# A change to a kernel

A Trainium2 kernel in raw Bass. Each change is traced through the code before it is run; then its result is given, and at the end why.

## The inputs

From the reference program:

~~~python
kernel_name = 'mk_gnn_preln_d2_gnn_r8_3df9b3'
~~~

The reference program's inputs, by name, type and shape:

~~~text
x: float32 [6250, 128]
src: int32 [106250]
dst: int32 [106250]
edge_attr_128: float32 [106250, 128]
L0_gnn_W_l1: float32 [128, 128]
L0_gnn_b_l1: float32 [128]
L0_gnn_W_r1: float32 [128, 128]
L0_gnn_W_l2: float32 [128, 128]
L0_gnn_b_l2: float32 [128]
L0_gnn_W_r2: float32 [128, 128]
L0_gnn_W_l3: float32 [128, 128]
L0_gnn_b_l3: float32 [128]
L0_gnn_W_r3: float32 [128, 128]
L1_gnn_mw1: float32 [256, 128]
L1_gnn_mb1: float32 [128]
L1_gnn_uw1: float32 [256, 128]
L1_gnn_ub1: float32 [128]
L1_gnn_uw2: float32 [128, 128]
L1_gnn_ub2: float32 [128]
~~~

## The kernel

This version passes the check below. Parts that the changes do not touch are left out, as marked.

~~~python
from contextlib import ExitStack
import concourse.bass as bass
from concourse import mybir
F32 = mybir.dt.float32
BF16 = mybir.dt.bfloat16
F16 = mybir.dt.float16
I32 = mybir.dt.int32
U32 = mybir.dt.uint32
ALU = mybir.AluOpType
ACT = mybir.ActivationFunctionType
AX_X = mybir.AxisListType.X
P = 128
N = 6250
D = 128
E = 106250
EPS = 1e-5
NTILE = -(-N // P)
NP = NTILE * P
JC = 4
CH = JC * P
NCH = -(-NTILE // JC)
JL = NTILE - (NCH - 1) * JC
BT = 3
W = 31
NT = -(-E // (P * BT)) * BT
NB = NT // BT
EP = NT * P
PAD_DST = 8191
HOTS = 4
HALF = 2 * BT
NHALF = -(-NT // HALF)
CW = 10
GT = 12
G = 100
RG = 5
NR = 9
R0 = 7
NG = NR * RG
NC = NG * GT
SPLIT = R0 * RG * GT
KW = NTILE * CW
KEYS = KW + NTILE
KS = KEYS + KEYS % 2
LB = 6
NPAIR = 4
NBANK = 3
FAR = 1.0e6
PIECE = [10, 10, 10, 10, 9]
NPIECE = len(PIECE)
RING = 2
DB = 4
DEGREE_AT = [12, 26, 40]
ADD_AT = [2, 4, 6, 8, 10]
NA = NP + G
assert sum(PIECE) == NTILE and KW <= 512 and RG * G <= 512 and NC * P <= E and GT % BT == 0 and GT % LB == 0
assert len(DEGREE_AT) * DB == GT and len(ADD_AT) == RG and ADD_AT[-1] < DEGREE_AT[0] and PAD_DST >= NP + W
ROUNDS = [R0, NR, NR, 0]
ROUNDS_BEFORE = [sum(ROUNDS[:l]) for l in range(4)]
FIRST = [r * RG * GT // BT for r in ROUNDS]
BLOCKS = [NB - f for f in FIRST]
BLOCKS_BEFORE = [sum(BLOCKS[:l]) for l in range(5)]
STEPS = [r * NTILE for r in ROUNDS]
LEAD, STEP_NUM, STEP_DEN = 90, 2, 5
BLOCK_FROM, BLOCK_NUM, BLOCK_DEN, BLOCK_TAIL = 13, 22, 5, 4
def steps_done(l, i):
    if l > 0:
        return i + 1
    counting = max(0, min(i, NC - 1) - LEAD + 1) * STEP_NUM // STEP_DEN
    return min(STEPS[0], counting + max(0, i - NC + 1))
def block_tick(l, n):
    if l > 0:
        return (n + 2) * STEPS[l] // (BLOCKS[l] + 1) - 1
    i = BLOCK_FROM + n * BLOCK_NUM // BLOCK_DEN
    in_count = (NC - BLOCK_FROM) * BLOCK_DEN // BLOCK_NUM
    return i if n < in_count else NC + BLOCK_TAIL * (n - in_count + 1)
TICKS = [NC + STEPS[0] - steps_done(0, NC - 1), STEPS[1], STEPS[2], 0]
assert all(block_tick(l, BLOCKS[l] - 1) < TICKS[l] and steps_done(l, TICKS[l] - 1) == STEPS[l] for l in range(3))
def ticks(l):
    n = 0
    for i in range(TICKS[l]):
        n0 = n
        while n < BLOCKS[l] and block_tick(l, n) <= i:
            n += 1
        yield i, range(n0, n), range(steps_done(l, i - 1) if i else 0, steps_done(l, i))
LAPS = 6
def slot(l, n):
    g = BLOCKS_BEFORE[l] + n
    return g % LAPS, g // LAPS
def after(eng, sem, value):
    if value > 0:
        eng.wait_ge(sem, value)
def staggered(*stages):
    for at in range(NCH + max(lag for lag, _ in stages)):
        for lag, stage in stages:
            if 0 <= at - lag < NCH:
                c = at - lag
                stage(c, c % 2, JC if c < NCH - 1 else JL)
def gnn_kernel(nc, x, src_t, dst_t, dst_first, tile_first, edge_T, WlT, bl, WrT, mw1, mb1, uw1, ub1, uw2, ub2, out):
    with ExitStack() as ctx:
        def sb(name, shape, dt=F32):
            return ctx.enter_context(nc.sbuf_tensor(name, shape, dt))
        def sem(name):
            return ctx.enter_context(nc.semaphore(name))
        bank = [ctx.enter_context(nc.psum_tensor(f"bank{b}", [P, 512], F32)) for b in range(8)]
        table = [nc.dram_tensor(f"table{l}", [NP, D], F32).ap() for l in range(4)]
        counts = nc.dram_tensor("counts", [NG, P, NTILE * G], F16).ap()
        ident = sb("ident", [P, P])
        ones = sb("ones", [P, P])
        ones_h = sb("ones_h", [P, P], BF16)
# ... lines 110 to 135 left out
        onehot = sb("onehot", [P, HOTS, BT, W])
        onehot_h = onehot[:, :, :, :].rearrange("p k t w -> p (k t w)").bitcast(BF16).rearrange(
            "p (k t w h) -> p k t w h", k=HOTS, t=BT, h=2)
        PIECES, PAIRS, LOWS, DEGS = RING * RG * PIECE[0] * G, NPAIR * KS, 2 * LB * P, DB * RG * G
        region = sb("region", [P, PIECES + PAIRS + LOWS + DEGS], BF16)
        ring = region[:, 0:PIECES].bitcast(F16).rearrange("p (q b n) -> p q b n", q=RING, b=RG)
        pairhot = region[:, PIECES:PIECES + PAIRS].rearrange("p (k n) -> p k n", k=NPAIR)
        lowhot = region[:, PIECES + PAIRS:PIECES + PAIRS + LOWS].rearrange("p (k j n) -> p k j n", k=2, j=LB)
        degree_hot = region[:, PIECES + PAIRS + LOWS:].rearrange("p (j b n) -> p j b n", j=DB, b=RG)
        EF, PRE = 2 * HALF * P, 2 * BT * D
        efT = region[:, 0:2 * EF].bitcast(F32).rearrange("p (q n) -> p q n", q=2)
        pre = region[:, 2 * EF:2 * EF + 2 * PRE].bitcast(F32).rearrange("p (q n) -> p q n", q=2)
        msg = region[:, 2 * EF + 2 * PRE:2 * EF + 4 * PRE].bitcast(F32).rearrange("p (q t d) -> p q t d", q=2, t=BT)
        scratch = region[:, :].bitcast(I32)
        wides = [KS, NT, NT, NC, NC, NC + 2, NC, NC, NC, NC, NT, NT]
        iota_i, dst_i, first_i, src_high, src_low, start_i, own_i, carry_i, offset_i, valid_i, outside_i, real_i = (
            scratch[:, sum(wides[:n]):sum(wides[:n + 1])] for n in range(len(wides)))
        start_f, own, carry, offset, valid, outside, real = (
            a.bitcast(F32) for a in (start_i, own_i, carry_i, offset_i, valid_i, outside_i, real_i))
        rest_rows = gath[:, 0:2 * JC, :].rearrange("p (q j) d -> p q j d", q=2)
        dense_sum = sb("dense_sum", [P, RG * G])
        SHARED = 2 * NTILE * G
# ... lines 158 to 173 left out
        const_built = sem("const_built")
        prep = sem("prep")
        PREP_PLACES, PREP_LEFT = 8, 40
        prep_act = sem("prep_act")
        left_sum = sem("left_sum")
        flag_ready = sem("flag_ready")
        gathered = [sem(f"gathered{s}") for s in range(LAPS * BT)]
        onehot_ready = sem("onehot_ready")
        block_summed = sem("block_summed")
        added = sem("added")
        lowhot_ready = sem("lowhot_ready")
        pairhot_ready = sem("pairhot_ready")
        starts_ready = sem("starts_ready")
# ... lines 187 to 190 left out
        counts_in = [sem(f"counts_in{q}") for q in range(RING)]
        piece_used = sem("piece_used")
        degree_hot_ready = sem("degree_hot_ready")
        degree_hot_used = sem("degree_hot_used")
        round_drained = sem("round_drained")
        dense_added = sem("dense_added")
        ef_in = [sem("ef_in0"), sem("ef_in1")]
        edge_mm = sem("edge_mm")
        pre_ready = sem("pre_ready")
        msg_ready = sem("msg_ready")
        acc_zeroed = sem("acc_zeroed")
        degree_zeroed = sem("degree_zeroed")
        out_written = [sem("out_written0"), sem("out_written1")]
# ... lines 204 to 206 left out
        LN = ["stats_ready", "var_ready", "std_ready", "rstd_ready", "y_ready", "hn_ready", "turned", "hT_ready"]
        CONV = ["agg_ready", "z_mm", "z_ready", "turned", "rows_ready", "res_ready"]
        PARTS = ["part0_ready", "part1_ready", "rest_ready", "parts_ready"]
        USED = [LN + PARTS, CONV + PARTS, CONV + PARTS, LN + ["agg_ready", "z_mm", "z_ready", "x1_ready", "hn_turned", "row_mm", "rows_ready", "h_added", "ub2_added"],
                ["z_mm", "z_ready", "row_mm", "rows_ready"]]
        USED[1] = USED[1] + ["sums_done", "degree_ready", "inverse_ready"]
        st = [{n: sem(f"n{k}_{n}") for n in names} for k, names in enumerate(USED)]
        LEFT = ["idx", "gathered", "onehot", "summed", "added"]
        lf = [{n: sem(f"left{l}_{n}") for n in LEFT + (["ef_in", "edge_mm", "pre", "msg"] if l == 3 else [])} for l in range(4)]
        def apart(eng):
            eng.sem_inc(passed, 1)
        def cols(c, n):
            return slice(c * CH, c * CH + n * P)
        def node_rows(t, c, n):
            return t[cols(c, n), :].rearrange("(j p) d -> p j d", p=P)
        def by_tile(b, n):
            return bank[b][:, 0:n * P].rearrange("p (j d) -> p j d", j=n)
        def kept(c, n):
            return acc[:, 1, cols(c, n)].rearrange("p (j d) -> p j d", j=n)
        def kept_rows(c, q, n):
            return kept(c, n)
        def hn_rows(c, q, n):
            return hn[:, q, 0:n]
        def rows_rows(c, q, n):
            return rows[:, q, 0:n]
        def count_bank(t):
            return bank[2 + t % NBANK][:, 0:KW].rearrange("p (h w) -> p h w", h=NTILE)
        def sum_bank(ordinal):
            return bank[6 - ordinal % 2][:, 0:RG * G]
        def piece_slot(l, r, p):
            x = NPIECE * (ROUNDS_BEFORE[l] + r) + p
            return x, x % RING
        block = ctx.enter_context(nc.Block())
        @block.sync
        def _(sp):
            sp.dma_start(dst_i, dst_t).then_inc(edges_in, 16)
# ... lines 243 to 256 left out
            def write_table(l, s, ready, of):
                def stage(c, q, n):
                    sp.wait_ge(s[ready], c + 1)
                    sp.dma_start(node_rows(table[l], c, n), of(c, q, n)).then_inc(table_in[l][q], 16)
                return stage
            staggered((0, write_table(0, st[0], "hn_ready", kept_rows)))
            def load_piece(l, r, p):
                at, w = sum(PIECE[:p]), PIECE[p]
                x, q = piece_slot(l, r, p)
                after(sp, piece_used, x - RING + 1)
                sp.dma_start(ring[:, q, :, 0:w * G],
                             counts[bass.ds(RG * r, RG), :, at * G:(at + w) * G].rearrange("b p n -> p b n")
                             ).then_inc(counts_in[q], 16)
            def load_edges(h):
                w = min(HALF, NT - h * HALF) * P
                after(sp, edge_mm, 2 * (h - 1))
                sp.dma_start(efT[:, h % 2, 0:w], edge_T[:, bass.ds(h * HALF * P, w)]).then_inc(ef_in[h % 2], 16)
            for l in range(4):
                if l < 3:
                    for r in range(ROUNDS[l]):
                        for p in range(NPIECE):
                            if l == 0 and p == 0:
                                groups = RG * (r + 1)
                                for k in range(2):
                                    sp.wait_ge(counts_out[k], 16 * ((groups + 1 - k) // 2))
                            if not (l > 0 and r == 0 and p < RING):
                                load_piece(l, r, p)
                    if l == 0:
                        for k in range(2):
                            sp.wait_ge(counts_out[k], 16 * ((NG + 1 - k) // 2))
                else:
                    for h in range(2, NHALF):
                        load_edges(h)
                sp.wait_ge(flag_ready, 1)
                n_left = sp.value_load(left_flag[0:1, 0:1], min_val=0, max_val=EP)
                with sp.If(n_left > 0):
                    s = lf[l]
                    with sp.Fori(0, NT) as t:
                        sp.wait_ge(s["added"], NCH * t + 1)
                        apart(sp)
                        sp.dma_start(idx_left[:, :], src_t[:, bass.ds(t, 1)],
                                     allow_slow_non_contiguous=True).then_inc(s["idx"], 16)
                        if l == 3:
                            sp.dma_start(ef_left, edge_T[:, bass.ds(t * P, P)]).then_inc(s["ef_in"], 16)
                    sp.wait_ge(s["added"], NCH * NT + 1)
                if l < 2:
                    for p in range(RING):
                        load_piece(l + 1, 0, p)
                elif l == 2:
                    sp.wait_ge(piece_used, NPIECE * ROUNDS_BEFORE[3])
                    for h in range(2):
                        load_edges(h)
                if l < 2:
                    staggered((0, write_table(l + 1, st[l + 1], "rows_ready", rows_rows)))
                elif l == 2:
                    def load_x(c, q, n):
                        after(sp, st[3]["x1_ready"], c - 1)
                        sp.dma_start(xin[:, q, 0:n], node_rows(x, c, n)).then_inc(x_in[q], 16)
                    staggered((9, write_table(3, st[3], "rows_ready", rows_rows)), (0, load_x))
            def write_out(c, q, n):
                sp.wait_ge(st[4]["rows_ready"], c + 1)
                sp.dma_start(node_rows(out, c, n), rows[:, q, 0:n]).then_inc(out_written[q], 16)
            staggered((0, write_out))
# ... lines 320 to 322 left out
        def _(pool):
# ... lines 324 to 332 left out
            def first_rest(s, of, to):
                def stage(c, q, n):
                    pool.wait_ge(s["part0_ready"], c + 1)
                    after(pool, s["parts_ready"], c - 1)
                    after(pool, s["part1_ready"], c - 1)
                    nc.gpsimd.tensor_tensor(to[:, q, 0:n], of(c, q, n), parts[:, 0, c * JC:c * JC + n, :], ALU.subtract).then_inc(s["rest_ready"], 1)
                return stage
            def third_part(s, of):
                def stage(c, q, n):
                    pool.wait_ge(s["part1_ready"], c + 1)
                    nc.gpsimd.tensor_tensor(parts[:, 2, c * JC:c * JC + n, :], of[:, q, 0:n], parts[:, 1, c * JC:c * JC + n, :],
                                            ALU.subtract).then_inc(s["parts_ready"], 1)
                return stage
            def zero(s):
                def stage(c, q, n):
                    pool.wait_ge(s["z_mm"], c + 1)
                    end = NA if c == NCH - 1 else (c + 1) * CH
                    nc.gpsimd.memset(acc[:, 0, c * CH:end], 0.0).then_inc(acc_zeroed, 1)
                return stage
            def add_h(c, q, n):
                pool.wait_ge(st[3]["hn_ready"], c + 1)
                nc.gpsimd.tensor_tensor(kept(c, n), kept(c, n), hn[:, q, 0:n], ALU.add).then_inc(st[3]["h_added"], 1)
            def add_ub2(c, q, n):
                pool.wait_ge(st[3]["h_added"], c + 1)
                nc.gpsimd.tensor_tensor(kept(c, n), kept(c, n), ub2_all[:, :, :].to_broadcast([P, n, D]), ALU.add).then_inc(st[3]["ub2_added"], 1)
            def at_least_one(c, q, n):
                if c == 0:
                    pool.wait_ge(st[1]["sums_done"], 1)
                to = acc[:, 1, cols(c, n)]
                nc.gpsimd.tensor_scalar(to, to, 1.0, None, ALU.max).then_inc(st[1]["degree_ready"], 1)
            pool.wait_ge(edges_in, 64)
            nc.gpsimd.memset(shared[:, :].bitcast(F32), 0.0).then_inc(starts_ready, 1)
            for l in range(4):
# ... lines 366 to 376 left out
                for n in range(BLOCKS[l]):
# ... lines 378 to 382 left out
                    apart(pool)
                    for j in range(BT):
                        t = BT * (FIRST[l] + n) + j
                        pool.indirect_dma_start(
                            out=gath[:, BT * place + j, :], out_offset=None, in_=table[l],
                            in_offset=bass.IndirectOffsetOnAxis(ap=src_sb[:, t:t + 1].bitcast(U32), axis=0),
                        ).then_inc(gathered[BT * place + j], 16)
                pool.wait_ge(flag_ready, 1)
                n_left = pool.value_load(left_flag[0:1, 0:1], min_val=0, max_val=EP)
                with pool.If(n_left > 0):
                    s = lf[l]
                    with pool.Fori(0, NT) as t:
                        pool.wait_ge(s["idx"], 16 * t + 16)
                        apart(pool)
                        pool.indirect_dma_start(
                            out=gath_left, out_offset=None, in_=table[l],
                            in_offset=bass.IndirectOffsetOnAxis(ap=idx_left[:, 0:1].bitcast(U32), axis=0),
                        ).then_inc(s["gathered"], 16)
        @block.scalar
        def _(act):
            act.wait_ge(const_built, 5)
            nc.scalar.copy(iota_h[:, :], iota_i).then_inc(prep_act, 1)
            def deviation(s):
                def stage(c, q, n):
                    act.wait_ge(s["var_ready"], c + 1)
                    nc.scalar.activation(std[:, q, 0:n], meanvar[:, q, 0:n, 1], ACT.Sqrt, bias=eps_col[:, 0:1]).then_inc(s["std_ready"], 1)
                return stage
            def positive(c, q, n):
                act.wait_ge(st[0]["y_ready"], c + 1)
                nc.scalar.activation(kept(c, n), kept(c, n), ACT.Relu).then_inc(st[0]["hn_ready"], 1)
            def features(s, turned, b):
                def stage(c, q, n):
                    act.wait_ge(s[turned], c + 1)
                    nc.scalar.copy(hT[:, cols(c, n)], bank[b + q][:, 0:n * P]).then_inc(s["hT_ready"], 1)
                return stage
            def second_part(s, of):
                def stage(c, q, n):
                    act.wait_ge(s["rest_ready"], c + 1)
                    nc.scalar.copy(parts[:, 1, c * JC:c * JC + n, :], of[:, q, 0:n]).then_inc(s["part1_ready"], 1)
                return stage
            def first_part(c, q, n):
                act.wait_ge(st[0]["hn_ready"], c + 1)
                nc.scalar.copy(parts[:, 0, c * JC:c * JC + n, :], kept(c, n)).then_inc(st[0]["part0_ready"], 1)
# ... lines 426 to 428 left out
            for l in range(4):
                if l == 0:
                    act.wait_ge(prep, PREP_PLACES)
                    act.wait_ge(starts_ready, 1)
                    for t in range(NC):
# ... lines 434 to 438 left out
                        after(act, counts_ready, t)
                        nc.scalar.copy(stage[:, g % 2, :, bass.ds(at, CW)], count_bank(t)).then_inc(counts_ready, 1)
                        if t % GT == GT - 1:
                            act.wait_ge(counts_ready, t + 1)
                            act.dma_start(counts[g], stage[:, g % 2].rearrange("p h w -> p (h w)")).then_inc(counts_out[g % 2], 16)
                elif l == 3:
                    for n in range(NB):
                        act.wait_ge(pre_ready, n + 1)
                        after(act, block_summed, BLOCKS_BEFORE[3] + n - 1)
                        nc.scalar.activation(msg[:, n % 2], pre[:, n % 2].rearrange("p (t d) -> p t d", t=BT),
                                             ACT.Silu).then_inc(msg_ready, 1)
                if l == 3:
                    act.wait_ge(flag_ready, 1)
                    n_left = act.value_load(left_flag[0:1, 0:1], min_val=0, max_val=EP)
                    with act.If(n_left > 0):
                        s = lf[3]
                        with act.Fori(0, NT) as t:
                            act.wait_ge(s["pre"], t + 1)
                            nc.scalar.activation(msg_left, pre_left, ACT.Silu).then_inc(s["msg"], 1)
                elif l < 2:
                    s = st[l + 1]
                    def convolved(c, q, n):
                        act.wait_ge(s["z_mm"], c + 1)
                        to = hT[:, cols(c, n)] if l == 0 else z[:, q, 0:n * P]
                        if l == 1:
                            after(act, s["res_ready"], c - 1)
                        nc.scalar.activation(to, bank[q][:, 0:n * P], ACT.Relu, bias=bcol[:, l:l + 1]).then_inc(s["z_ready"], 1)
                    def by_rows(c, q, n):
                        act.wait_ge(s["turned"], c + 1)
                        after(act, table_in[l + 1][q], 16 * (c // 2))
                        after(act, s["rest_ready"], c - 1)
                        nc.scalar.copy(rows[:, q, 0:n], by_tile(2 + q, n)).then_inc(s["rows_ready"], 1)
                        nc.scalar.copy(parts[:, 0, c * JC:c * JC + n, :], by_tile(2 + q, n)).then_inc(s["part0_ready"], 1)
                    staggered((4, second_part(s, hn)), (2, by_rows), (0, convolved))
                else:
                    s = st[3]
                    def convolved(c, q, n):
                        act.wait_ge(s["z_mm"], c + 1)
                        after(act, s["turned"], c - 1)
                        nc.scalar.activation(z[:, q, 0:n * P], bank[q][:, 0:n * P], ACT.Identity, bias=bcol[:, 2:3]).then_inc(s["z_ready"], 1)
                    def normalised(c, q, n):
                        act.wait_ge(s["y_ready"], c + 1)
                        after(act, s["hn_turned"], c - 1)
                        after(act, s["h_added"], c - 1)
                        for j in range(n):
                            m = nc.scalar.activation(hn[:, q, j, :], kept(c, n)[:, j, :], ACT.Relu, scale=rstd[:, q, j:j + 1], bias=shift[:, q, j:j + 1])
                        m.then_inc(s["hn_ready"], 1)
                    staggered((7, features(s, "hn_turned", 4)), (5, normalised), (4, deviation(s)), (0, convolved))
            s = st[4]
            def updated(c, q, n):
                act.wait_ge(s["z_mm"], c + 1)
                after(act, s["row_mm"], c - 1)
                nc.scalar.activation(z[:, q, 0:n * P], bank[q][:, 0:n * P], ACT.Silu, bias=bcol[:, 3:4]).then_inc(s["z_ready"], 1)
            staggered((0, updated))
        @block.tensor
        def _(pe):
            pe.wait_ge(const_built, 5)
            def turn_rows(s, of, turned, b):
                def stage(c, q, n):
                    pe.wait_ge(s["hn_ready"], c + 1)
                    after(pe, s["hT_ready"], c - 1)
                    for j in range(n):
                        m = nc.tensor.transpose(bank[b + q][:, j * P:(j + 1) * P], of(c, q, n)[:, j, :], ident[:, :])
                    m.then_inc(s[turned], 1)
                return stage
            staggered((0, turn_rows(st[0], kept_rows, "turned", 2)))
            pe.wait_ge(st[0]["hT_ready"], NCH)
            pe.wait_ge(prep, PREP_LEFT)
            nc.tensor.matmul(bank[7][:, 0:1], ones[:, :], left_n[:, :], start=True, stop=True).then_inc(left_sum, 1)
            pe.wait_ge(consts_in, 16 * 11)
            pe.wait_ge(flag_ready, 1)
            def sum_block(l, n, rows_of):
                done = BLOCKS_BEFORE[l] + n
                place, fills = slot(l, n)
                pe.wait_ge(onehot_ready, done + 1)
                after(pe, added, done - 1)
                for j in range(BT):
                    t = BT * place + j
                    if l < 3:
                        pe.wait_ge(gathered[t], 16 * fills + 16)
                    mm = nc.tensor.matmul(bank[n % 2][:, 0:W], rows_of(t, j), onehot[:, n % HOTS, j, :], start=(j == 0), stop=(j == BT - 1))
                if l == 0:
                    for j in range(BT):
                        mm = nc.tensor.matmul(bank[n % 2][:, W:2 * W], ones_h[:, :], onehot_h[:, n % HOTS, j, :, 1], start=(j == 0), stop=(j == BT - 1))
                mm.then_inc(block_summed, 1)
            def low_of(t):
                return lowhot[:, t // LB % 2, t % LB, :]
            def count_tile(t):
                if t % LB == 0:
                    pe.wait_ge(lowhot_ready, t // LB + 1)
                pe.wait_ge(pairhot_ready, t + 1)
                after(pe, counts_ready, t - NBANK + 1)
                mm = nc.tensor.matmul(count_bank(t), low_of(t), pairhot[:, t % NPAIR, 0:KW].rearrange("p (h w) -> p h w", h=NTILE),
                                      start=True, stop=(t == 0))
                if t > 0:
                    mm = nc.tensor.matmul(count_bank(t)[:, :, 0:1], low_of(t - 1),
                                          pairhot[:, (t - 1) % NPAIR, KW:KEYS].rearrange("p (h o) -> p h o", o=1), start=False, stop=True)
                mm.then_inc(tile_counted, 1)
            def dense_step(l, d):
                r, hi = d // NTILE, d % NTILE
                ordinal = ROUNDS_BEFORE[l] + r
                p = hi // PIECE[0]
                h = hi % PIECE[0]
                x, q = piece_slot(l, r, p)
                if h == 0:
                    pe.wait_ge(counts_in[q], 16 * (x // RING + 1))
                if hi == 0:
                    after(pe, round_drained, ordinal - 1)
                if hi % JC == 0 and r == 0:
                    pe.wait_ge(st[l]["parts_ready"], hi // JC + 1)
                for a in range(3):
                    mm = nc.tensor.matmul(sum_bank(ordinal).rearrange("p (b n) -> p b n", b=RG), parts[:, a, hi, :],
                                          ring[:, q, :, h * G:(h + 1) * G],
                                          start=(hi == 0 and a == 0), stop=(hi == NTILE - 1 and a == 2))
                if h == PIECE[p] - 1:
                    mm.then_inc(piece_used, 1)
                if l == 0 and hi in DEGREE_AT:
                    b = DEGREE_AT.index(hi)
                    pe.wait_ge(degree_hot_ready, len(DEGREE_AT) * r + b + 1)
                    if b == 0:
                        after(pe, dense_added, RG * r)
                    for j in range(DB):
                        mm = nc.tensor.matmul(bank[7][:, 0:RG * G], ones_h[:, :], degree_hot[:, j].rearrange("p b n -> p (b n)"),
                                              start=(b == 0 and j == 0), stop=(b == len(DEGREE_AT) - 1 and j == DB - 1))
                    mm.then_inc(degree_hot_used, 1)
            def edge_products(n):
                h = n // 2
                if n % 2 == 0:
                    pe.wait_ge(ef_in[h % 2], 16 * (h // 2) + 16)
                after(pe, pre_ready, n - 1)
                for j in range(BT):
                    t = (n % 2) * BT + j
                    mm = nc.tensor.matmul(bank[4 + n % 2][:, j * D:(j + 1) * D], efT[:, h % 2, t * P:(t + 1) * P],
                                          mw[:, 1, :], start=True, stop=True)
                mm.then_inc(edge_mm, 1)
            for l in range(4):
                for i, blocks, steps in ticks(l):
                    if l == 0 and i < NC:
                        count_tile(i)
                    for n in blocks:
                        sum_block(l, n, lambda t, j: gath[:, t, :])
                    for d in steps:
                        dense_step(l, d)
                if l == 3:
                    edge_products(0)
                    for n in range(NB):
                        if n + 1 < NB:
                            edge_products(n + 1)
                        pe.wait_ge(msg_ready, n + 1)
                        sum_block(3, n, lambda t, j, n=n: msg[:, n % 2, j, :])
                n_left = pe.value_load(left_flag[0:1, 0:1], min_val=0, max_val=EP)
                with pe.If(n_left > 0):
                    s = lf[l]
                    with pe.Fori(0, NT) as t:
                        if l == 3:
                            pe.wait_ge(s["ef_in"], 16 * t + 16)
                            nc.tensor.matmul(bank[5][:, 0:D], ef_left, mw[:, 1, :], start=True, stop=True).then_inc(s["edge_mm"], 1)
                            pe.wait_ge(s["msg"], t + 1)
                        else:
                            pe.wait_ge(s["gathered"], 16 * t + 16)
                        for c in range(NCH):
                            w = min(CH, NP - c * CH)
                            pe.wait_ge(s["onehot"], NCH * t + c + 1)
                            mm = nc.tensor.matmul(bank[4][:, 0:w], gath_left if l < 3 else msg_left, hot_left[:, 0:w],
                                                  start=True, stop=True)
                            if l == 0:
                                mm = nc.tensor.matmul(bank[5][:, 0:w], ones[:, :], hot_left[:, 0:w], start=True, stop=True)
                            mm.then_inc(s["summed"], 1)
                    pe.wait_ge(s["added"], NCH * NT + 1)
                if l == 3:
                    break
                s = st[l + 1]
                def convolve(c, q, n):
                    pe.wait_ge(s["agg_ready"], c + 1)
                    after(pe, s["z_ready"], c - 1)
                    nc.tensor.matmul(bank[q][:, 0:n * P], wl[:, l, :], acc[:, 0, cols(c, n)], start=True, stop=False)
                    nc.tensor.matmul(bank[q][:, 0:n * P], wr[:, l, :], hT[:, cols(c, n)], start=False, stop=True).then_inc(s["z_mm"], 1)
                def turn_features(c, q, n):
                    pe.wait_ge(s["res_ready"] if l == 1 else s["z_ready"], c + 1)
                    after(pe, s["part0_ready"] if l < 2 else s["x1_ready"], c - 1)
                    for j in range(n):
                        of = z[:, q, j * P:(j + 1) * P] if l == 2 else hT[:, c * CH + j * P:c * CH + (j + 1) * P]
                        mm = nc.tensor.transpose(bank[2 + q][:, j * P:(j + 1) * P], of, ident[:, :])
                    mm.then_inc(s["turned"], 1)
                def message_rows(c, q, n):
                    pe.wait_ge(s["hT_ready"], c + 1)
                    after(pe, s["rows_ready"], c - 1)
                    for j in range(n):
                        to = bank[6 + q][:, j * P:(j + 1) * P]
                        mm = nc.tensor.matmul(to, hT[:, c * CH + j * P:c * CH + (j + 1) * P], mw[:, 0, :], start=True, stop=True)
                    mm.then_inc(s["row_mm"], 1)
                if l < 2:
                    staggered((2, turn_features), (0, convolve))
# ... lines 632 to 634 left out
            s = st[4]
            pe.wait_ge(added, BLOCKS_BEFORE[4])
            def update(c, q, n):
                after(pe, s["z_ready"], c - 1)
                nc.tensor.matmul(bank[q][:, 0:n * P], uw[:, 0, :], hT[:, cols(c, n)], start=True, stop=False)
                nc.tensor.matmul(bank[q][:, 0:n * P], uw[:, 1, :], acc[:, 0, cols(c, n)], start=False, stop=True).then_inc(s["z_mm"], 1)
            def update_rows(c, q, n):
                pe.wait_ge(s["z_ready"], c + 1)
                after(pe, s["rows_ready"], c - 1)
                for j in range(n):
                    to = bank[2 + q][:, j * P:(j + 1) * P]
                    mm = nc.tensor.matmul(to, z[:, q, j * P:(j + 1) * P], uw2_sb[:, :], start=True, stop=True)
                mm.then_inc(s["row_mm"], 1)
            staggered((2, update_rows), (0, update))
        @block.vector
        def _(dve):
# ... lines 651 to 653 left out
                def stage(c, q, n):
                    before(c, q, n)
                    of = kept(c, n)
                    for j in range(n):
                        m = nc.vector.bn_stats(stats[:, q, j, :], of[:, j, :])
                    m.then_inc(s["stats_ready"], 1)
                    dve.wait_ge(s["stats_ready"], c + 1)
                    after(dve, s["std_ready"], c - 1)
                    for j in range(n):
                        m = nc.vector.bn_aggr(meanvar[:, q, j, :], stats[:, q, j, :])
                    m.then_inc(s["var_ready"], 1)
                return stage
            def normalise(c, q, n):
                s = st[0]
                dve.wait_ge(s["std_ready"], c + 1)
                nc.vector.reciprocal(rstd[:, q, 0:n], std[:, q, 0:n]).then_inc(s["rstd_ready"], 1)
                dve.wait_ge(s["rstd_ready"], c + 1)
                for j in range(n):
                    to = kept(c, n)[:, j, :]
                    m = nc.vector.tensor_scalar(to, to, meanvar[:, q, j, 0:1], rstd[:, q, j:j + 1], ALU.subtract, ALU.mult)
                m.then_inc(s["y_ready"], 1)
            def x_loaded(c, q, n):
                dve.wait_ge(x_chunk_in[c], 16)
            def first_rest(s, of, to):
                def stage(c, q, n):
                    dve.wait_ge(s["part0_ready"], c + 1)
                    after(dve, s["parts_ready"], c - 1)
                    after(dve, s["part1_ready"], c - 1)
                    nc.vector.tensor_tensor(to[:, q, 0:n], of(c, q, n), parts[:, 0, c * JC:c * JC + n, :], ALU.subtract).then_inc(s["rest_ready"], 1)
                return stage
# ... lines 684 to 697 left out
            def step(ins):
                steps[0] += 1
                ins.then_inc(prep, 1)
                dve.wait_ge(prep, steps[0])
# ... lines 702 to 757 left out
            for l in range(4):
                R = 2 if l == 0 else 1
                def hot(n):
                    after(dve, block_summed, BLOCKS_BEFORE[l] + n - HOTS + 1)
                    b = rel[:, bass.ds(FIRST[l] + n, 1), :].rearrange("p o t -> p t o").to_broadcast([P, BT, W])
                    nc.vector.tensor_tensor(onehot[:, n % HOTS], iota_w, b, ALU.is_equal).then_inc(onehot_ready, 1)
                def add(n):
                    if n == 0:
                        dve.wait_ge(acc_zeroed, NCH * (l + 1))
                    done = BLOCKS_BEFORE[l] + n
                    w0 = dve.value_load(first_row[0:1, bass.ds(FIRST[l] + n, 1)], min_val=0, max_val=N - 1)
                    dve.wait_ge(block_summed, done + 1)
                    after(dve, added, done)
                    to = acc[:, 0:R, bass.ds(w0, W)]
                    nc.vector.tensor_tensor(to, to, bank[n % 2][:, 0:R * W].rearrange("p (r w) -> p r w", r=R), ALU.add).then_inc(added, 1)
                def drain_round(r):
                    ordinal = ROUNDS_BEFORE[l] + r
                    dve.wait_ge(piece_used, NPIECE * (ordinal + 1))
                    after(dve, dense_added, RG * ordinal)
                    for b in range(RG):
                        m = nc.vector.scalar_tensor_tensor(out=dense_sum[:, b * G:(b + 1) * G], in0=iota_f[:, 0:G],
                                                           scalar=width[:, RG * r + b:RG * r + b + 1], in1=sum_bank(ordinal)[:, b * G:(b + 1) * G],
                                                           op0=ALU.is_lt, op1=ALU.mult)
                    m.then_inc(round_drained, 1)
# ... lines 782 to 795 left out
                def low_hot(b):
                    if b > 1:
                        dve.wait_ge(tile_counted, LB * (b - 1) + 1)
                    of = low[:, b * LB:(b + 1) * LB].rearrange("p (j o) -> p j o", o=1).to_broadcast([P, LB, P])
                    among = iota_h[:, 0:P].rearrange("p (o n) -> p o n", o=1).to_broadcast([P, LB, P])
                    nc.vector.tensor_tensor(lowhot[:, b % 2], among, of, ALU.is_equal).then_inc(lowhot_ready, 1)
                def pair_hot(t):
                    after(dve, tile_counted, t - NPAIR + 2)
                    nc.vector.tensor_scalar(pairhot[:, t % NPAIR, :], iota_h[:, :], key[:, t:t + 1], None, ALU.is_equal).then_inc(pairhot_ready, 1)
                def hot_degree(r, b):
                    after(dve, degree_hot_used, len(DEGREE_AT) * r + b)
                    among = iota_f[:, 0:G].rearrange("p (o n) -> p o n", o=1).to_broadcast([P, RG, G])
                    for j in range(DB):
                        of = group_rel[:, RG * r:RG * (r + 1), b * DB + j:b * DB + j + 1].to_broadcast([P, RG, G])
                        m = nc.vector.tensor_tensor(degree_hot[:, j], among, of, ALU.is_equal)
                    m.then_inc(degree_hot_ready, 1)
# ... lines 812 to 823 left out
                    dve.wait_ge(st[0]["rest_ready"], NCH)
                    nc.vector.memset(acc[:, 1, :], 0.0).then_inc(degree_zeroed, 1)
                    dve.wait_ge(degree_zeroed, 1)
                def add_features(n):
                    dve.wait_ge(edge_mm, n + 1)
                    place, fills = slot(3, n)
                    for j in range(BT):
                        dve.wait_ge(gathered[BT * place + j], 16 * fills + 16)
                    after(dve, msg_ready, n - 1)
                    nc.vector.tensor_tensor(pre[:, n % 2], bank[4 + n % 2][:, 0:BT * D],
                                            gath[:, BT * place:BT * (place + 1), :].rearrange("p t d -> p (t d)"), ALU.add).then_inc(pre_ready, 1)
                summed = 0
                for i, blocks, steps in ticks(l):
                    if l == 0 and i < NC:
                        if i % LB == 0 and 0 < i < NC - LB:
                            low_hot(i // LB + 1)
# ... lines 840 to 862 left out
                    for k in range(2):
                        dve.wait_ge(counts_out[k], 16 * ((NG + 1 - k) // 2))
                if l == 3:
                    for n in range(NB):
                        hot(n)
                        add_features(n)
                        if n:
                            add(n - 1)
                    add(NB - 1)
                n_left = dve.value_load(left_flag[0:1, 0:1], min_val=0, max_val=EP)
                dve.wait_ge(added, BLOCKS_BEFORE[l + 1])
                with dve.If(n_left > 0):
                    s = lf[l]
                    nc.vector.memset(hot_left, 0.0).then_inc(s["added"], 1)
                    with dve.Fori(0, NT) as t:
                        if l == 3:
                            dve.wait_ge(s["edge_mm"], t + 1)
                            dve.wait_ge(s["gathered"], 16 * t + 16)
                            nc.vector.tensor_tensor(pre_left, bank[5][:, 0:D], gath_left, ALU.add).then_inc(s["pre"], 1)
                        for c in range(NCH):
                            w = min(CH, NP - c * CH)
                            dve.wait_ge(s["added"], NCH * t + c + 1)
                            nc.vector.tensor_scalar(hot_left, iota_f[:, :], float(CH * c), left[:, bass.ds(t, 1)],
                                                    ALU.add, ALU.is_equal).then_inc(s["onehot"], 1)
                            dve.wait_ge(s["summed"], NCH * t + c + 1)
                            to = acc[:, 0, c * CH:c * CH + w]
                            m = nc.vector.tensor_tensor(to, to, bank[4][:, 0:w], ALU.add)
                            if l == 0:
                                to = acc[:, 1, c * CH:c * CH + w]
                                m = nc.vector.tensor_tensor(to, to, bank[5][:, 0:w], ALU.add)
                            m.then_inc(s["added"], 1)
                    dve.wait_ge(s["added"], NCH * NT + 1)
                if l == 3:
                    break
# ... lines 897 to 899 left out
                def inverse(c, q, n):
                    dve.wait_ge(s["degree_ready"], c + 1)
                    to = acc[:, 1, cols(c, n)]
                    nc.vector.reciprocal(to, to).then_inc(s["inverse_ready"], 1)
                def average(c, q, n):
                    if l == 0:
                        dve.wait_ge(s["inverse_ready"], c + 1)
                    to = acc[:, 0, cols(c, n)]
                    nc.vector.tensor_tensor(to, to, acc[:, 1, cols(c, n)], ALU.mult).then_inc(s["agg_ready"], 1)
                def add_input(c, q, n):
                    dve.wait_ge(s["z_ready"], c + 1)
                    to = hT[:, cols(c, n)]
                    nc.vector.tensor_tensor(to, z[:, q, 0:n * P], to, ALU.add).then_inc(s["res_ready"], 1)
                def residual(c, q, n):
                    dve.wait_ge(s["turned"], c + 1)
                    dve.wait_ge(x_in[q], 16 * (c // 2) + 16)
                    nc.vector.tensor_tensor(kept(c, n), xin[:, q, 0:n], by_tile(2 + q, n), ALU.add).then_inc(s["x1_ready"], 1)
                    dve.wait_ge(s["x1_ready"], c + 1)
                def scale_and_shift(c, q, n):
                    dve.wait_ge(s["std_ready"], c + 1)
                    after(dve, s["hn_ready"], c - 1)
                    nc.vector.reciprocal(rstd[:, q, 0:n], std[:, q, 0:n]).then_inc(s["rstd_ready"], 1)
                    dve.wait_ge(s["rstd_ready"], c + 1)
                    nc.vector.scalar_tensor_tensor(out=shift[:, q, 0:n], in0=meanvar[:, q, 0:n, 0], scalar=-1.0, in1=rstd[:, q, 0:n],
                                                   op0=ALU.mult, op1=ALU.mult).then_inc(s["y_ready"], 1)
                def with_bias(c, q, n):
                    dve.wait_ge(s["row_mm"], c + 1)
                    after(dve, table_in[3][q], 16 * (c // 2))
                    nc.vector.tensor_tensor(rows[:, q, 0:n], by_tile(6 + q, n), mb1_all[:, :, :].to_broadcast([P, n, D]),
                                            ALU.add).then_inc(s["rows_ready"], 1)
                if l == 0:
                    staggered((1, average), (0, inverse))
# ... lines 932 to 936 left out
            def result(c, q, n):
                dve.wait_ge(s["row_mm"], c + 1)
                dve.wait_ge(st[3]["ub2_added"], c + 1)
                after(dve, out_written[q], 16 * (c // 2))
                nc.vector.tensor_tensor(rows[:, q, 0:n], by_tile(2 + q, n), kept(c, n), ALU.add).then_inc(s["rows_ready"], 1)
            staggered((0, result))
def kernel(**inputs):
# ... lines 944 to 949 left out
    edge_T = np.zeros((D, EP), a["edge_attr_128"].dtype)
# ... lines 951 to 967 left out
    args = [nc.dram_tensor(f"in_{n}", v.shape, mybir.dt.from_np(v.dtype), kind="ExternalInput").ap() for n, v in arrays.items()]
    out = nc.dram_tensor("out", (NP, D), F32, kind="ExternalOutput").ap()
# ... lines 970 to 973 left out
~~~

## The check

Each version is built for the chip and then run in the instruction-level simulator with its race detector on. The run must end, and the outputs must be finite and agree with the reference within bounds. A version can fail by a data race, a semaphore race, a deadlock, NaN or inf, wrong values, a read of memory that it has not written, or a refusal by the build. The simulator fills memory that was never written with NaN and refuses most reads of bytes that still belong to an earlier tile.

## Change 1, to the kernel above

~~~diff
--- before.py
+++ after.py
@@ -26,7 +26,13 @@
 NB = NT // BT
 EP = NT * P
 PAD_DST = 8191
-HOTS = 4
+HOTS = 6
+SUM_BANKS = [2, 5, 5, 3]
+NPRE = 4
+AHEAD = 4
+EDGE_BANKS = 5
+NEF = 6
+ADD_LAG = 3
 HALF = 2 * BT
 NHALF = -(-NT // HALF)
 CW = 10
@@ -82,7 +88,7 @@
         while n < BLOCKS[l] and block_tick(l, n) <= i:
             n += 1
         yield i, range(n0, n), range(steps_done(l, i - 1) if i else 0, steps_done(l, i))
-LAPS = 6
+LAPS = 8
 def slot(l, n):
     g = BLOCKS_BEFORE[l] + n
     return g % LAPS, g // LAPS
@@ -142,10 +148,10 @@
         pairhot = region[:, PIECES:PIECES + PAIRS].rearrange("p (k n) -> p k n", k=NPAIR)
         lowhot = region[:, PIECES + PAIRS:PIECES + PAIRS + LOWS].rearrange("p (k j n) -> p k j n", k=2, j=LB)
         degree_hot = region[:, PIECES + PAIRS + LOWS:].rearrange("p (j b n) -> p j b n", j=DB, b=RG)
-        EF, PRE = 2 * HALF * P, 2 * BT * D
-        efT = region[:, 0:2 * EF].bitcast(F32).rearrange("p (q n) -> p q n", q=2)
-        pre = region[:, 2 * EF:2 * EF + 2 * PRE].bitcast(F32).rearrange("p (q n) -> p q n", q=2)
-        msg = region[:, 2 * EF + 2 * PRE:2 * EF + 4 * PRE].bitcast(F32).rearrange("p (q t d) -> p q t d", q=2, t=BT)
+        EF, PRE = NEF * HALF * P, NPRE * BT * D
+        efT = region[:, 0:2 * EF].bitcast(F32).rearrange("p (q n) -> p q n", q=NEF)
+        pre = region[:, 2 * EF:2 * EF + 2 * PRE].bitcast(F32).rearrange("p (q n) -> p q n", q=NPRE)
+        msg = region[:, 2 * EF + 2 * PRE:2 * EF + 4 * PRE].bitcast(F32).rearrange("p (q t d) -> p q t d", q=NPRE, t=BT)
         scratch = region[:, :].bitcast(I32)
         wides = [KS, NT, NT, NC, NC, NC + 2, NC, NC, NC, NC, NT, NT]
         iota_i, dst_i, first_i, src_high, src_low, start_i, own_i, carry_i, offset_i, valid_i, outside_i, real_i = (
@@ -177,7 +183,7 @@
         prep_act = sem("prep_act")
         left_sum = sem("left_sum")
         flag_ready = sem("flag_ready")
-        gathered = [sem(f"gathered{s}") for s in range(LAPS * BT)]
+        gathered = [sem(f"gathered{s}") for s in range(LAPS)]
         onehot_ready = sem("onehot_ready")
         block_summed = sem("block_summed")
         added = sem("added")
@@ -194,7 +200,7 @@
         degree_hot_used = sem("degree_hot_used")
         round_drained = sem("round_drained")
         dense_added = sem("dense_added")
-        ef_in = [sem("ef_in0"), sem("ef_in1")]
+        ef_in = [sem(f"ef_in{q}") for q in range(NEF)]
         edge_mm = sem("edge_mm")
         pre_ready = sem("pre_ready")
         msg_ready = sem("msg_ready")
@@ -233,6 +239,10 @@
             return bank[2 + t % NBANK][:, 0:KW].rearrange("p (h w) -> p h w", h=NTILE)
         def sum_bank(ordinal):
             return bank[6 - ordinal % 2][:, 0:RG * G]
+        def summed_in(l, n):
+            return bank[n % SUM_BANKS[l]]
+        def edge_bank(n):
+            return bank[SUM_BANKS[3] + n % EDGE_BANKS]
         def piece_slot(l, r, p):
             x = NPIECE * (ROUNDS_BEFORE[l] + r) + p
             return x, x % RING
@@ -269,8 +279,8 @@
                              ).then_inc(counts_in[q], 16)
             def load_edges(h):
                 w = min(HALF, NT - h * HALF) * P
-                after(sp, edge_mm, 2 * (h - 1))
-                sp.dma_start(efT[:, h % 2, 0:w], edge_T[:, bass.ds(h * HALF * P, w)]).then_inc(ef_in[h % 2], 16)
+                after(sp, edge_mm, 2 * (h - NEF + 1))
+                sp.dma_start(efT[:, h % NEF, 0:w], edge_T[:, bass.ds(h * HALF * P, w)]).then_inc(ef_in[h % NEF], 16)
             for l in range(4):
                 if l < 3:
                     for r in range(ROUNDS[l]):
@@ -285,7 +295,7 @@
                         for k in range(2):
                             sp.wait_ge(counts_out[k], 16 * ((NG + 1 - k) // 2))
                 else:
-                    for h in range(2, NHALF):
+                    for h in range(NEF, NHALF):
                         load_edges(h)
                 sp.wait_ge(flag_ready, 1)
                 n_left = sp.value_load(left_flag[0:1, 0:1], min_val=0, max_val=EP)
@@ -304,7 +314,7 @@
                         load_piece(l + 1, 0, p)
                 elif l == 2:
                     sp.wait_ge(piece_used, NPIECE * ROUNDS_BEFORE[3])
-                    for h in range(2):
+                    for h in range(NEF):
                         load_edges(h)
                 if l < 2:
                     staggered((0, write_table(l + 1, st[l + 1], "rows_ready", rows_rows)))
@@ -386,7 +396,7 @@
                         pool.indirect_dma_start(
                             out=gath[:, BT * place + j, :], out_offset=None, in_=table[l],
                             in_offset=bass.IndirectOffsetOnAxis(ap=src_sb[:, t:t + 1].bitcast(U32), axis=0),
-                        ).then_inc(gathered[BT * place + j], 16)
+                        ).then_inc(gathered[place], 16)
                 pool.wait_ge(flag_ready, 1)
                 n_left = pool.value_load(left_flag[0:1, 0:1], min_val=0, max_val=EP)
                 with pool.If(n_left > 0):
@@ -444,8 +454,8 @@
                 elif l == 3:
                     for n in range(NB):
                         act.wait_ge(pre_ready, n + 1)
-                        after(act, block_summed, BLOCKS_BEFORE[3] + n - 1)
-                        nc.scalar.activation(msg[:, n % 2], pre[:, n % 2].rearrange("p (t d) -> p t d", t=BT),
+                        after(act, block_summed, BLOCKS_BEFORE[3] + n - NPRE + 1)
+                        nc.scalar.activation(msg[:, n % NPRE], pre[:, n % NPRE].rearrange("p (t d) -> p t d", t=BT),
                                              ACT.Silu).then_inc(msg_ready, 1)
                 if l == 3:
                     act.wait_ge(flag_ready, 1)
@@ -511,15 +521,15 @@
                 done = BLOCKS_BEFORE[l] + n
                 place, fills = slot(l, n)
                 pe.wait_ge(onehot_ready, done + 1)
-                after(pe, added, done - 1)
+                after(pe, added, done - SUM_BANKS[l] + 1)
+                if l < 3:
+                    pe.wait_ge(gathered[place], 16 * BT * (fills + 1))
                 for j in range(BT):
                     t = BT * place + j
-                    if l < 3:
-                        pe.wait_ge(gathered[t], 16 * fills + 16)
-                    mm = nc.tensor.matmul(bank[n % 2][:, 0:W], rows_of(t, j), onehot[:, n % HOTS, j, :], start=(j == 0), stop=(j == BT - 1))
+                    mm = nc.tensor.matmul(summed_in(l, n)[:, 0:W], rows_of(t, j), onehot[:, n % HOTS, j, :], start=(j == 0), stop=(j == BT - 1))
                 if l == 0:
                     for j in range(BT):
-                        mm = nc.tensor.matmul(bank[n % 2][:, W:2 * W], ones_h[:, :], onehot_h[:, n % HOTS, j, :, 1], start=(j == 0), stop=(j == BT - 1))
+                        mm = nc.tensor.matmul(summed_in(l, n)[:, W:2 * W], ones_h[:, :], onehot_h[:, n % HOTS, j, :, 1], start=(j == 0), stop=(j == BT - 1))
                 mm.then_inc(block_summed, 1)
             def low_of(t):
                 return lowhot[:, t // LB % 2, t % LB, :]
@@ -564,11 +574,11 @@
             def edge_products(n):
                 h = n // 2
                 if n % 2 == 0:
-                    pe.wait_ge(ef_in[h % 2], 16 * (h // 2) + 16)
-                after(pe, pre_ready, n - 1)
+                    pe.wait_ge(ef_in[h % NEF], 16 * (h // NEF) + 16)
+                after(pe, pre_ready, n - EDGE_BANKS + 1)
                 for j in range(BT):
                     t = (n % 2) * BT + j
-                    mm = nc.tensor.matmul(bank[4 + n % 2][:, j * D:(j + 1) * D], efT[:, h % 2, t * P:(t + 1) * P],
+                    mm = nc.tensor.matmul(edge_bank(n)[:, j * D:(j + 1) * D], efT[:, h % NEF, t * P:(t + 1) * P],
                                           mw[:, 1, :], start=True, stop=True)
                 mm.then_inc(edge_mm, 1)
             for l in range(4):
@@ -580,12 +590,14 @@
                     for d in steps:
                         dense_step(l, d)
                 if l == 3:
-                    edge_products(0)
+                    pe.wait_ge(st[3]["rows_ready"], NCH)
+                    for n in range(AHEAD):
+                        edge_products(n)
                     for n in range(NB):
-                        if n + 1 < NB:
-                            edge_products(n + 1)
+                        if n + AHEAD < NB:
+                            edge_products(n + AHEAD)
                         pe.wait_ge(msg_ready, n + 1)
-                        sum_block(3, n, lambda t, j, n=n: msg[:, n % 2, j, :])
+                        sum_block(3, n, lambda t, j, n=n: msg[:, n % NPRE, j, :])
                 n_left = pe.value_load(left_flag[0:1, 0:1], min_val=0, max_val=EP)
                 with pe.If(n_left > 0):
                     s = lf[l]
@@ -769,7 +781,7 @@
                     dve.wait_ge(block_summed, done + 1)
                     after(dve, added, done)
                     to = acc[:, 0:R, bass.ds(w0, W)]
-                    nc.vector.tensor_tensor(to, to, bank[n % 2][:, 0:R * W].rearrange("p (r w) -> p r w", r=R), ALU.add).then_inc(added, 1)
+                    nc.vector.tensor_tensor(to, to, summed_in(l, n)[:, 0:R * W].rearrange("p (r w) -> p r w", r=R), ALU.add).then_inc(added, 1)
                 def drain_round(r):
                     ordinal = ROUNDS_BEFORE[l] + r
                     dve.wait_ge(piece_used, NPIECE * (ordinal + 1))
@@ -827,10 +839,9 @@
                 def add_features(n):
                     dve.wait_ge(edge_mm, n + 1)
                     place, fills = slot(3, n)
-                    for j in range(BT):
-                        dve.wait_ge(gathered[BT * place + j], 16 * fills + 16)
-                    after(dve, msg_ready, n - 1)
-                    nc.vector.tensor_tensor(pre[:, n % 2], bank[4 + n % 2][:, 0:BT * D],
+                    dve.wait_ge(gathered[place], 16 * BT * (fills + 1))
+                    after(dve, msg_ready, n - NPRE + 1)
+                    nc.vector.tensor_tensor(pre[:, n % NPRE], edge_bank(n)[:, 0:BT * D],
                                             gath[:, BT * place:BT * (place + 1), :].rearrange("p t d -> p (t d)"), ALU.add).then_inc(pre_ready, 1)
                 summed = 0
                 for i, blocks, steps in ticks(l):
@@ -866,9 +877,10 @@
                     for n in range(NB):
                         hot(n)
                         add_features(n)
-                        if n:
-                            add(n - 1)
-                    add(NB - 1)
+                        if n >= ADD_LAG:
+                            add(n - ADD_LAG)
+                    for n in range(NB - ADD_LAG, NB):
+                        add(n)
                 n_left = dve.value_load(left_flag[0:1, 0:1], min_val=0, max_val=EP)
                 dve.wait_ge(added, BLOCKS_BEFORE[l + 1])
                 with dve.If(n_left > 0):
~~~

### Trace

1. Hunks in order.
- Constants: HOTS 4→6; new SUM_BANKS, NPRE, AHEAD, EDGE_BANKS, NEF, ADD_LAG.
- LAPS 6→8: `slot`, gather places.
- `efT`, `pre`, `msg`: resized views of `region`.
- `gathered`: one semaphore per place instead of per row group. `ef_in`: six semaphores.
- `summed_in`, `edge_bank`: new PSUM bank maps.
- SP `load_edges`, its steady loop and its preload: NEF slots.
- Pool: gather increments.
- ACT: `msg`/`pre` slots and the `block_summed` wait.
- PE: `sum_block`, `edge_products`, the layer 3 loop with a new `rows_ready` wait.
- DVE: `add`, `add_features`, layer 3 order with ADD_LAG.

2. Sizes. NT = 831, NB = 277, NHALF = 139, NTILE = 49, NCH = 13, NC = 540, KS = 540. BLOCKS = [137, 97, 97, 277], BLOCKS_BEFORE = [0, 137, 234, 331, 608].
`region` holds 10000 + 2160 + 1536 + 2000 = 15696 bf16 elements. EF = 6·6·128 = 4608, so `efT` is 0:9216. PRE = 4·3·128 = 1536, so `pre` is 9216:12288 and `msg` is 12288:15360. All lie inside. Bitcast, `efT` has 4608 words over 6 slots of 768 = HALF·P; `pre` has 4 slots of 384. Shapes agree.

3. Does the larger overlay hit something live? `pre` now covers the ring tail, `pairhot` and part of `lowhot`; `msg` covers `lowhot` and `degree_hot`. Those hot tiles are read by PE only in layer 0. DVE writes `pre` after `dve.wait_ge(edge_mm, n + 1)`, which PE raises after all its layer 0 to 2 matmuls. ACT writes `msg` after `pre_ready`. For the ring, SP waits `piece_used` ≥ 5·25 = 125 before preloading `efT`. Every ring read has then completed.

4. Space. `onehot` grows 6·372 − 4·372 = 744 bytes. `gath` presumably grows by 6 rows of 512 bytes = 3072. Its allocation is in lines 110 to 135, left out, so the total cannot be formed. `onehot_h` uses k=HOTS, consistent.

5. Edge slots. Load h waits `edge_mm` ≥ 2(h−5). Slot h%6 was last held by h−6, whose products are blocks 2h−12 and 2h−11, complete at 2h−10 = 2(h−5). For h = 6 that is 2. For h = 138 it waits for 266, with w = 3·128, and block 276 reads t = 0..2 only. PE waits `16 * (h // NEF) + 16`: h = 5 gives 16, h = 6 gives 32 on semaphore 0, h = 138 gives 384 on semaphore 0. The next load on a semaphore follows PE's wait on the previous value, so no other DMA can fill the count.

6. Shared `gathered[place]`. Three DMAs raise it by 48 per fill. The Trainium skill, on DMA semaphores, warns that two in-flight DMAs on one semaphore make a partial count ambiguous, while the full count means everything landed. Here the wait is `16 * BT * (fills + 1)`: g = 0 waits 48; g = 137 is place 1, fills 17, waits 864; g = 607 is place 7, fills 75, waits 3648. Each is the total of all DMAs issued there, provided the next fill starts after the consumer. That gate is in lines 378 to 382, left out; the printed gather targets `BT * place + j`, so the same gate must protect the data. No intermediate value is waited on.

7. Sum banks inside a layer. Block n reuses bank n%K last read by add(n−K), complete at `added` = done−K+1, exactly the new wait. Layer 0 uses banks 0,1 beside count banks 2..4, dense 5,6 and bank 7. Layers 1,2 use 0..4 beside dense 5,6. Layer 3 uses 0..2 beside edge banks 3..7. No overlap. DVE's `add` reads the same `summed_in(l, n)`.

8. Sum banks across a layer. Layer 1 block 0 waits only `added` ≥ 133. Can blocks 132..136 still be unread? `convolve` waits `agg_ready`, raised by DVE after `dve.wait_ge(added, BLOCKS_BEFORE[l + 1])`. Bank 4's count reads on ACT precede its conv work, which PE observes through `z_ready`. Closed.

9. Banks 2 and 3 at the start of layers 1 and 2 deserve more. ACT `by_rows` reads `by_tile(2 + q, n)` twice: first raising `rows_ready`, then `part0_ready`. The last chunk, c = 12, reads bank 2. Layer 1 block 2 writes bank 2 at tick 4·441//98 − 1 = 17, when the dense steps have demanded only `parts_ready` ≥ 5, and `turn_features` demanded only `part0_ready` ≥ 11. Is chunk 12's second read ordered? Block 2 waits for gathered rows. Table writes alone prove only `rows_ready` = 13. However, `parts_ready` comes only from Pool's `third_part`, which waits `part1_ready` 13, behind `rest_ready`, behind `part0_ready` 13. If Pool runs that stage before its gather loop, the gather, and PE's wait on it, follow the second read. The placement is in lines 366 to 376, left out; the printed gather loop shows no such stage inside. A Pool program placing it after the loop would stall, since hi = 48 of round 0 needs `parts_ready` 13 while 97 gathers need `gath` places freed by later PE ticks. With 8 places, PE stops at hi = 48 at the latest, with about nine blocks summed, so Pool could never finish the loop. The stage therefore precedes it, at least in part, and the edge holds.

10. One-hot slots. `hot(n)` waits done−5, and slot n%6 was used by n−6, complete at done−5. At a layer boundary DVE has waited for every `added`, hence every sum, before the next layer's `hot(0)`. The layer 0..2 lookahead is partly in lines 840 to 862; the new wait in `hot` is looser.

11. Start of layer 3 on PE. `pe.wait_ge(st[3]["rows_ready"], NCH)` covers DVE's reads of banks 6,7. Banks 4,5 are read by `features`, and `message_rows` already waited `hT_ready` 13. Banks 2,3 are covered by `x1_ready`, earlier on DVE, and 0,1 by `z_ready`. Products 0..3 go to banks 3,4,5,6, product 4 to 7, product 5 to bank 3 after `pre_ready` ≥ 1. Each output is 384 columns, within one bank as the Trainium skill's PSUM page requires. Could `rows_ready` never reach 13? DVE's `with_bias` precedes layer 3 on DVE and needs only `row_mm` and `table_in[3]`.

12. `pre` and `msg` reuse. DVE waits `msg_ready` ≥ n−3, freeing the slot of n−4. ACT waits `block_summed` ≥ 331+n−3, freeing msg n−4. PE reads `msg[:, n % NPRE]` after `msg_ready` n+1. All exact.

13. Progress in layer 3.
- PE trip n: product n+4 needs pre 0..n−1; then msg n; then sum n needs adds through n−3.
- DVE trip n: hot(n), add_features(n), add(n−3), the last needing sum n−3.
- First trips: DVE 0,1,2 need products 0..2 but no layer 3 sum; PE sums 0,1,2 need no layer 3 add.
- Trip 3: add(0) needs sum 0, done; PE sum 3 needs `added` ≥ 332, add(0).
- Middle n = 100: DVE's pre 100 follows add(96), which needs sum 96; PE sum 100 needs add(97), which needs sum 97. All wanted sums are earlier.
- Last: sum 276 needs add(273), issued in DVE trip 276; then 274, 275, 276 drain. Total `added` reaches 608, matching PE's wait before `update`.
SP never waits on a product ahead of what its loaded halves permit.

14. Final stage. `update` writes banks 0,1 and `update_rows` 2,3 after `added` = 608. DVE's edge reads of bank 3 precede its last add, and `block_summed` precedes that. The optional left path writes 4,5 after `msg_ready` 277 or `onehot`, so those reads are over too.

15. Weighing. Every reuse distance, bank map and wait printed matches its buffer depth, and the layer 3 order makes progress. The riskiest new access is PE's write of bank 2 by block 2 of layers 1 and 2 against ACT's second `by_rows` read; `pool.wait_ge(s["part1_ready"], c + 1)` closes it through the gather. Remaining doubt lies in unprinted allocation size and gather gating. The forecast is that the version passes.

Verdict before the run: it passes the check (chance of passing: 82 in 100).

### Result

The version passed the check. It also gave the right result on a Trainium2 chip.

## Why change 1 passed

A near version failed with a data race:

~~~text
PsumBankConflict: PSUM bank conflict (core 0): PE WRITE(bank1) and the earlier DVE READ(bank1) both use PSUM bank 1, partitions 0-31, and nothing orders them: the earlier instruction is DVE instruction #1195 and engine PE is only synchronized with DVE instructions through #1194.
Prior Instruction I-35580 : DVE TensorTensor out=[dt.float32@acc_set:R[DVE_tmp_35583][[12744, 128], [6372, 2], [1, 31]]] in=[dt.float32@acc_set:R[DVE_tmp_35583][[12744, 128], [6372, 2], [1, 31]], dt.float32@bank1_set+186:[[512, 128], [1, 62]]] op=AluOpType.add  update:S[added]++1
[cut]
~~~

From that version to this one (the hunks that bear on the fault; 2 others are left out):

~~~diff
--- before.py
+++ after.py
@@ -28,8 +28,8 @@
 PAD_DST = 8191
 HOTS = 6
-SUMS = 8
+SUM_BANKS = [2, 5, 5, 3]
 NPRE = 4
 AHEAD = 4
-EDGE_BANKS = 6
+EDGE_BANKS = 5
 NEF = 6
 ADD_LAG = 3
@@ -240,7 +240,8 @@
         def sum_bank(ordinal):
             return bank[6 - ordinal % 2][:, 0:RG * G]
-        def sum_slot(n, at, w):
-            at += n // 2 % (SUMS // 2) * 2 * W
-            return bank[n % 2][:, at:at + w]
+        def summed_in(l, n):
+            return bank[n % SUM_BANKS[l]]
+        def edge_bank(n):
+            return bank[SUM_BANKS[3] + n % EDGE_BANKS]
         def piece_slot(l, r, p):
             x = NPIECE * (ROUNDS_BEFORE[l] + r) + p
@@ -521,13 +522,13 @@
                 place, fills = slot(l, n)
                 pe.wait_ge(onehot_ready, done + 1)
-                after(pe, added, done - SUMS + 1)
+                after(pe, added, done - SUM_BANKS[l] + 1)
                 if l < 3:
                     pe.wait_ge(gathered[place], 16 * BT * (fills + 1))
                 for j in range(BT):
                     t = BT * place + j
-                    mm = nc.tensor.matmul(sum_slot(n, 0, W), rows_of(t, j), onehot[:, n % HOTS, j, :], start=(j == 0), stop=(j == BT - 1))
+                    mm = nc.tensor.matmul(summed_in(l, n)[:, 0:W], rows_of(t, j), onehot[:, n % HOTS, j, :], start=(j == 0), stop=(j == BT - 1))
                 if l == 0:
                     for j in range(BT):
-                        mm = nc.tensor.matmul(sum_slot(n, W, W), ones_h[:, :], onehot_h[:, n % HOTS, j, :, 1], start=(j == 0), stop=(j == BT - 1))
+                        mm = nc.tensor.matmul(summed_in(l, n)[:, W:2 * W], ones_h[:, :], onehot_h[:, n % HOTS, j, :, 1], start=(j == 0), stop=(j == BT - 1))
                 mm.then_inc(block_summed, 1)
             def low_of(t):
@@ -781,5 +782,5 @@
                     after(dve, added, done)
                     to = acc[:, 0:R, bass.ds(w0, W)]
-                    nc.vector.tensor_tensor(to, to, sum_slot(n, 0, R * W).rearrange("p (r w) -> p r w", r=R), ALU.add).then_inc(added, 1)
+                    nc.vector.tensor_tensor(to, to, summed_in(l, n)[:, 0:R * W].rearrange("p (r w) -> p r w", r=R), ALU.add).then_inc(added, 1)
                 def drain_round(r):
                     ordinal = ROUNDS_BEFORE[l] + r
~~~

The likeliest break was reuse of a partial-sum bank. PE may write a bank only after DVE has read the block that was there. `summed_in` gives block n `bank[n % SUM_BANKS[l]]`. The wait `after(pe, added, done - SUM_BANKS[l] + 1)` requires add(n−K), the last reader, to be complete. In layer 0, K = 2, so this is the `done - 1` of the passing kernel.

The near version kept two banks but packed four 62-column slots into each, and waited only for `done - SUMS + 1`, that is done−7. The slot columns are disjoint, but the bank is shared. Its message shows DVE's add reading `bank1_set+186`. Since 186 = 3·62, this is slot 3, block n ≡ 7 mod 8; the two-row `acc` operand makes it layer 0. PE was ordered only through #1194, one short of the reader #1195. The PE instruction is not named; likely it belongs to block n+2, whose wait reaches only n−5.

The rule that decides is that two engines may not touch one bank and quadrant unordered, even at different columns. The message reports it and the Trainium skill's PSUM page states it for the chip. The near version on a chip: not run.

The trace in hindsight. The forecast was right. Step 7 decided it: the wait equals the bank depth. Two counts are false.
- Step 8, "Can blocks 132..136 still be unread?": `added` ≥ 133 covers blocks 0..132, leaving 133..136.
- Step 9, "about nine blocks summed": block 9 has tick 11·441//98 − 1 = 48 and precedes dense step 48, so ten.

Neither changes the conclusion. Steps 4, 6, 9 and 10 rest partly on left-out lines: the size of `gath`, the gather gate, Pool's stage placement (a guess by elimination) and the lookahead. The pass settles for the simulator that the build had space and no race was flagged there; Pool's placement stays unprinted.

To carry over. When a change deepens partial-sum buffering in PSUM, check that the writer's wait matches the number of separate banks, not the number of column slots packed into them.
